# Input transposes moved from the tensor engine to SBUF-to-SBUF block DMAs plus 32×32 vector-engine transposes

A Trainium2 kernel in raw Bass, reviewed for correctness before it was run.

## The reference

~~~python
import numpy as np
import jax
import jax.numpy as jnp
def _softmax(x, axis=-1):
    return jax.nn.softmax(x, axis=axis)
def _gelu(x):
    return jax.nn.gelu(x, approximate=True)
def _silu(x):
    return jax.nn.silu(x)
def _sigmoid(x):
    return jax.nn.sigmoid(x)
def _layernorm(x, axis=-1, eps=1e-05):
    m = jnp.mean(x, axis=axis, keepdims=True)
    v = jnp.var(x, axis=axis, keepdims=True)
    return (x - m) / jnp.sqrt(v + eps)
def _scatter_add(tgt, idx, src, axis=0):
    return tgt.at[idx].add(src)
def _segment_sum(src, seg, n):
    return jax.ops.segment_sum(src, seg, n)
kernel_name = 'mk_cond_resid_d1_seqx_r2_372cbf'
def setup_inputs(seed: int=0):
    np.random.seed(seed)
    _w = jnp.asarray
    def _rec_inputs():
        import jax
        import jax.numpy as jnp
        _rk = jax.random.key(seed)
        x = -0.0003929 + 0.9999 * jax.random.normal(jax.random.fold_in(_rk, 1), (128, 128, 512), jnp.float32)
        _lenS = 128 - jax.random.randint(jax.random.fold_in(_rk, 7), (128,), 0, max(1, 128 // 4) + 1, jnp.int32)
        _lenS2 = 128 - jax.random.randint(jax.random.fold_in(_rk, 8), (128,), 0, max(1, 128 // 4) + 1, jnp.int32)
        cond_1024 = 0.00782532 + 1.00527 * jax.random.normal(jax.random.fold_in(_rk, 11), (128, 512), jnp.float32)
        return (x, cond_1024)
    x, cond_1024 = _rec_inputs()
    def _L0_cond_setup():
        import jax, jax.numpy as jnp
        import numpy as np
        EPS = 1e-08
        key = jax.random.key(seed)
        ks = jax.random.split(key, 8)
        B, S, D, H = (8, 1024, 512, 512)
        scale = 1.0 / np.sqrt(D)
        return {'input_seq': jax.random.normal(ks[0], (B, S, D), dtype=jnp.float32), 'initial_hidden': jax.random.normal(ks[1], (B, H), dtype=jnp.float32), 'W_f': jax.random.normal(ks[2], (H, D), dtype=jnp.float32) * scale, 'b_f': jnp.zeros((H,), dtype=jnp.float32), 'W_i': jax.random.normal(ks[3], (H, D), dtype=jnp.float32) * scale, 'b_i': jnp.zeros((H,), dtype=jnp.float32), 'W_h': jax.random.normal(ks[4], (H, D), dtype=jnp.float32) * scale, 'b_h': jnp.zeros((H,), dtype=jnp.float32)}
    _L0_cond_all = _L0_cond_setup()
    _L0_cond_in = {k: v for k, v in _L0_cond_all.items() if k in ('W_f', 'b_f', 'W_i', 'b_i', 'W_h', 'b_h')}
    del _L0_cond_all
    return {'x': x, 'cond_1024': cond_1024, 'L0_cond_W_f': _L0_cond_in['W_f'], 'L0_cond_b_f': _L0_cond_in['b_f'], 'L0_cond_W_i': _L0_cond_in['W_i'], 'L0_cond_b_i': _L0_cond_in['b_i'], 'L0_cond_W_h': _L0_cond_in['W_h'], 'L0_cond_b_h': _L0_cond_in['b_h']}
def reference(x, cond_1024, L0_cond_W_f, L0_cond_b_f, L0_cond_W_i, L0_cond_b_i, L0_cond_W_h, L0_cond_b_h):
    import jax
    import jax.numpy as jnp
    def _L0_cond_ref(input_seq, initial_hidden, W_f, b_f, W_i, b_i, W_h, b_h):
        import jax, jax.numpy as jnp
        import numpy as np
        EPS = 1e-08
        forget_gate = jax.nn.sigmoid(jnp.einsum('bsd,hd->bsh', input_seq, W_f) + b_f)
        input_gate = jax.nn.sigmoid(jnp.einsum('bsd,hd->bsh', input_seq, W_i) + b_i)
        gate_sum = forget_gate + input_gate + EPS
        forget_norm = forget_gate / gate_sum
        input_norm = input_gate / gate_sum
        candidate = jnp.einsum('bsd,hd->bsh', input_seq, W_h) + b_h
        new_info = input_norm * candidate
        log_ret = jnp.log(forget_norm + EPS)
        log_cumprod = jnp.cumsum(log_ret, axis=1)
        B, _, H = log_cumprod.shape
        padded = jnp.concatenate([jnp.zeros((B, 1, H), dtype=log_cumprod.dtype), log_cumprod], axis=1)
        scaling = jnp.exp(log_cumprod[:, -1:, :] - padded[:, :-1, :])
        hidden = jnp.cumsum(scaling * new_info, axis=1)
        hidden = hidden + jnp.exp(log_cumprod) * initial_hidden[:, None, :]
        return hidden
    x = x + _L0_cond_ref(x, cond_1024, L0_cond_W_f, L0_cond_b_f, L0_cond_W_i, L0_cond_b_i, L0_cond_W_h, L0_cond_b_h)
    return x
_drawn_inputs = setup_inputs
def setup_inputs(seed=0):
    import zlib
    import numpy as np
    out = dict(_drawn_inputs(seed))
    spreads = {'L0_cond_b_f': (0.0, 2.0), 'L0_cond_b_i': (0.0, 2.0), 'L0_cond_b_h': (0.0, 2.0)}
    factors = {'L0_cond_W_f': 3.734, 'L0_cond_W_i': 3.713}
    for name, (base, spread) in spreads.items():
        noise = np.random.default_rng([zlib.crc32(name.encode()), seed]).standard_normal(out[name].shape)
        drawn = base * np.exp(spread * noise) if base else spread * noise
        out[name] = jnp.asarray(drawn.astype(out[name].dtype))
    for name, factor in factors.items():
        out[name] = (out[name] * factor).astype(out[name].dtype)
    return out
~~~

## The kernel before

This version passed the check below.

~~~python
from contextlib import ExitStack
import concourse.bass as bass
from concourse import mybir
P = 128
F32 = mybir.dt.float32
F32R = mybir.dt.float32r
ALU = mybir.AluOpType
ACT = mybir.ActivationFunctionType
BATCH, TIME, DIM = 128, 128, 512
HIDDEN = 512
GB = 4
GROUPS = BATCH // GB
TOK = GB * TIME
KC = DIM // P
HC = HIDDEN // P
PAD = TIME + 1
SLOTS = 4
EPS = 1e-8
FORGET, INPUT, CAND = range(3)
assert TIME == P and TOK == 512 and GROUPS % SLOTS == 0 and KC == HC == GB == 4
def build(nc, x, cond, w_f, b_f, w_i, b_i, w_h, b_h, out):
    ctx = ExitStack()
    with ctx:
        def sb(name, shape, dt=F32):
            return ctx.enter_context(nc.sbuf_tensor(name, shape, dt))
        def bank(name):
            return ctx.enter_context(nc.psum_tensor(name, [P, TOK], F32))
        def sem(name):
            return ctx.enter_context(nc.semaphore(name))
        x_tile = [sb(f"x_tile{s}", [P, GB, DIM]) for s in range(SLOTS)]
        xt_high = [sb(f"xt_high{s}", [P, KC, TOK], F32R) for s in range(2)]
        xt_low = [sb(f"xt_low{s}", [P, KC, TOK], F32R) for s in range(2)]
        wt_high = sb("wt_high", [P, 3, KC, HIDDEN], F32R)
        wt_low = sb("wt_low", [P, 3, KC, HIDDEN], F32R)
        forget = sb("forget", [P, HC, TOK])
        inp = sb("inp", [P, HC, TOK])
        norm = sb("norm", [P, HC, TOK])
        info = sb("info", [P, HC, TOK])
        log_ret = sb("log_ret", [P, HC, GB * PAD])
        cum_log = sb("cum_log", [P, HC, GB * PAD])
        decay = sb("decay", [P, HC, TOK])
        scaled = sb("scaled", [P, HC, TOK])
        keep_pad = sb("keep_pad", [P, GB * PAD])
        keep = sb("keep", [P, TOK])
        ident = sb("ident", [P, P])
        eps = sb("eps", [P, 1])
        cond_rows = sb("cond_rows", [BATCH, HIDDEN])
        cond_t = sb("cond_t", [P, HC, BATCH])
        cond_group = sb("cond_group", [P, HC, GB])
        bias_rows = sb("bias_rows", [3 * HC, P])
        bias = sb("bias", [P, 3 * HC])
        last_decay = x_tile[GROUPS % SLOTS]
        w_rows = [forget, inp, norm]
        logit_bank = [[bank(f"logits{s}_{k}") for k in range(3)] for s in range(2)]
        xt_bank = bank("xt_bank")
        ht_bank = bank("ht_bank")
        w_banks = [*logit_bank[1], ht_bank]
        first_banks = [xt_bank, *logit_bank[0]]
        last_banks = [ht_bank, *logit_bank[0]]
        x_loaded = [sem(f"x_loaded{s}") for s in range(SLOTS)]
        stored = [sem(f"stored{s}") for s in range(SLOTS)]
        last_stored = [sem(f"last_stored{b}") for b in range(GB)]
        w_loaded = [sem(f"w_loaded{h}") for h in range(HC)]
        small_loaded = [sem("bias_loaded"), sem("cond_loaded")]
        consts_zeroed = sem("consts_zeroed")
        ident_ready = sem("ident_ready")
        consts_ready = sem("consts_ready")
        small_transposed = sem("small_transposed")
        small_ready = sem("small_ready")
        w_transposed = sem("w_transposed")
        w_high_ready = sem("w_high_ready")
        w_low_ready = sem("w_low_ready")
        xt_ready = sem("xt_ready")
        x_high_ready = sem("x_high_ready")
        x_low_ready = sem("x_low_ready")
        logits_ready = [sem(f"logits_ready{k}") for k in range(3)]
        forget_ready = sem("forget_ready")
        input_ready = sem("input_ready")
        gate_sum_ready = sem("gate_sum_ready")
        cand_gated = sem("cand_gated")
        log_sum_ready = sem("log_sum_ready")
        recip_ready = sem("recip_ready")
        forget_normed = sem("forget_normed")
        info_ready = sem("info_ready")
        log_ret_ready = sem("log_ret_ready")
        cum_log_ready = sem("cum_log_ready")
        scaling_ready = sem("scaling_ready")
        cond_group_ready = sem("cond_group_ready")
        info_scaled = sem("info_scaled")
        info_summed = sem("info_summed")
        hidden_ready = sem("hidden_ready")
        ht_ready = sem("ht_ready")
        out_ready = sem("out_ready")
        def quarters(it, k, more=0):
            return it * (4 * SLOTS) + (4 * k + more)
        def decay_of(last_group):
            return last_decay if last_group else decay
        def seg(t, h):
            return t[:, h, :].rearrange("p (b s) -> p b s", s=PAD)
        block = ctx.enter_context(nc.Block())
        @block.sync
        def _(sp):
            def load(it, k):
                s = k % SLOTS
                first = it * (SLOTS * GB) + k * GB
                sp.dma_start(
                    x_tile[s][:, :, :], x[bass.ds(first, GB), :, :].rearrange("b s d -> s b d")
                ).then_inc(x_loaded[s], 16)
            def store(it, k):
                s = k % SLOTS
                first = it * (SLOTS * GB) + k * GB
                sp.wait_ge(out_ready, quarters(it, k, 4))
                sp.dma_start(
                    out[bass.ds(first, GB), :, :].rearrange("b s d -> s b d"), x_tile[s][:, :, :]
                ).then_inc(stored[s], 16)
            def store_last(it, k):
                for b in range(GB):
                    sp.wait_ge(out_ready, quarters(it, k, b + 1))
                    sp.dma_start(
                        out[GB * (it * SLOTS + k) + b, :, :], x_tile[k % SLOTS][:, b, :]
                    ).then_inc(last_stored[b], 16)
            def period(it, k, more):
                store(it, k - 1)
                if more:
                    sp.wait_ge(stored[(k - 1) % SLOTS], it * 16 + 16 * ((k - 1) // SLOTS + 1))
                    load(it, k + SLOTS - 1)
            def load_weights(h):
                for rows, w in zip(w_rows, (w_f, w_i, w_h)):
                    sp.dma_start(
                        rows[:, h, :], w[h * P : (h + 1) * P, :]
                    ).then_inc(w_loaded[h], 16)
            load_weights(0)
            load(0, 0)
            for k, b in enumerate((b_f, b_i, b_h)):
                sp.dma_start(
                    bias_rows[k * HC : (k + 1) * HC, :], b.rearrange("(c p) -> c p", p=P)
                ).then_inc(small_loaded[0], 16)
            for h in range(1, HC):
                load_weights(h)
            sp.dma_start(cond_rows[:, :], cond).then_inc(small_loaded[1], 16)
            for k in range(1, SLOTS):
                load(0, k)
            with sp.Fori(0, GROUPS // SLOTS - 1) as it:
                for k in range(1, SLOTS + 1):
                    period(it, k, True)
            for k in range(1, SLOTS):
                period(GROUPS // SLOTS - 1, k, False)
            store_last(GROUPS // SLOTS - 1, SLOTS - 1)
            for s in range(SLOTS):
                sp.wait_ge(stored[s], 16 * (GROUPS // SLOTS - (s == SLOTS - 1)))
            for b in range(GB):
                sp.wait_ge(last_stored[b], 16)
        @block.gpsimd
        def _(pool):
            nc.gpsimd.memset(ident[:, :], 0.0).then_inc(consts_zeroed, 1)
            pool.wait_ge(consts_zeroed, 1)
            nc.gpsimd.affine_select(
                out=ident[:, :], in_=ident[:, :], compare_op=ALU.not_equal, fill=1.0,
                base=0, pattern=[[-1, P]], channel_multiplier=1,
            ).then_inc(ident_ready, 1)
            def sum_gates(it, k, h, first=False):
                pool.wait_ge(input_ready, quarters(it, k, h + 1))
                if not first:
                    pool.wait_ge(info_ready, quarters(it, k, h - 3))
                nc.gpsimd.tensor_tensor(
                    norm[:, h, :], forget[:, h, :], inp[:, h, :], ALU.add
                ).then_inc(gate_sum_ready, 1)
            def take_cond(it, k, first=False):
                if first:
                    pool.wait_ge(small_ready, 2)
                else:
                    pool.wait_ge(hidden_ready, quarters(it, k))
                nc.gpsimd.tensor_copy(
                    cond_group[:, :, :], cond_t[:, :, bass.ds(it * (SLOTS * GB) + k * GB, GB)]
                ).then_inc(cond_group_ready, 1)
            def period(it, k, first=False):
                sum_gates(it, k, 0, first)
                sum_gates(it, k, 1, first)
                take_cond(it, k, first)
                sum_gates(it, k, 2, first)
                sum_gates(it, k, 3, first)
            period(0, 0, first=True)
            with pool.Fori(0, GROUPS // SLOTS - 1) as it:
                for k in range(1, SLOTS + 1):
                    period(it, k)
            for k in range(1, SLOTS):
                period(GROUPS // SLOTS - 1, k)
        @block.scalar
        def _(act):
            def split_high(it, k, c, source=xt_bank):
                act.wait_ge(xt_ready, quarters(it, k, c + 1))
                nc.scalar.copy(xt_high[k % 2][:, c, :], source[:, :]).then_inc(x_high_ready, 1)
            def recurrence(it, k, split, chunks=range(HC), last_group=False):
                decay = decay_of(last_group)
                nc.scalar.preload_act_table_set("natural_log_exp_and_others")
                for h in chunks:
                    act.wait_ge(gate_sum_ready, quarters(it, k, h + 1))
                    nc.scalar.activation(
                        norm[:, h, :], norm[:, h, :], ACT.Ln, bias=eps[:, 0:1]
                    ).then_inc(log_sum_ready, 1)
                for h in chunks:
                    act.wait_ge(log_sum_ready, quarters(it, k, h + 1))
                    nc.scalar.activation(
                        norm[:, h, :], norm[:, h, :], ACT.Exp, scale=-1.0
                    ).then_inc(recip_ready, 1)
                if split:
                    split_high(it, k + 2, 0)
                for h in chunks:
                    act.wait_ge(forget_normed, quarters(it, k, h + 1))
                    nc.scalar.activation(
                        seg(log_ret, h)[:, :, 1:PAD],
                        forget[:, h, :].rearrange("p (b s) -> p b s", s=TIME),
                        ACT.Ln, bias=eps[:, 0:1],
                    ).then_inc(log_ret_ready, 1)
                if last_group:
                    act.wait_ge(hidden_ready, quarters(it, k))
                    act.wait_ge(stored[GROUPS % SLOTS], 16 * (GROUPS // SLOTS))
                else:
                    act.wait_ge(ht_ready, quarters(it, k))
                for h in chunks:
                    act.wait_ge(cum_log_ready, quarters(it, k, h + 1))
                    cum = seg(cum_log, h)
                    nc.scalar.activation(
                        decay[:, h, :].rearrange("p (b s) -> p b s", s=TIME), cum[:, :, 1:PAD], ACT.Exp
                    )
                    for b in range(GB):
                        last = nc.scalar.activation(
                            scaled[:, h, b * TIME : (b + 1) * TIME], cum[:, b, 0:TIME],
                            ACT.Exp, bias=cum[:, b, TIME:PAD], scale=-1.0,
                        )
                    last.then_inc(scaling_ready, 1)
                    if split and h == 1:
                        split_high(it, k + 2, 1)
            def gates(it, k, split, chunks=range(HC)):
                nc.scalar.preload_act_table_set("sigmoid_and_others")
                for h in chunks:
                    for kind, gate, ready in ((FORGET, forget, forget_ready), (INPUT, inp, input_ready)):
                        act.wait_ge(logits_ready[kind], quarters(it, k, h + 1))
                        nc.scalar.activation(
                            gate[:, h, :], logit_bank[h % 2][kind][:, :], ACT.Sigmoid,
                            bias=bias[:, kind * HC + h : kind * HC + h + 1],
                        ).then_inc(ready, 1)
                    if split and h in (1, 2):
                        split_high(it, k + 1, h + 1)
            def weights_high(h):
                for kind in range(3):
                    n = 3 * h + kind
                    act.wait_ge(w_transposed, n + 1)
                    nc.scalar.copy(
                        wt_high[:, kind, :, h * P : (h + 1) * P],
                        w_banks[n % len(w_banks)][:, :].rearrange("p (c u) -> p c u", u=P),
                    ).then_inc(w_high_ready, 1)
            weights_high(0)
            for c in range(KC):
                split_high(0, 0, c, first_banks[c])
            weights_high(1)
            act.wait_ge(small_transposed, 1)
            nc.scalar.copy(bias[:, :], logit_bank[0][CAND][:, 0 : 3 * HC]).then_inc(small_ready, 1)
            weights_high(2)
            weights_high(3)
            act.wait_ge(small_transposed, 2)
            nc.scalar.copy(cond_t[:, :, :], xt_bank[:, :]).then_inc(small_ready, 1)
            for c in range(2):
                split_high(0, 1, c)
            act.wait_ge(small_ready, 1)
            act.wait_ge(consts_ready, 4)
            act.wait_ge(w_transposed, 3 * HC)
            gates(0, 0, True)
            with act.Fori(0, GROUPS // SLOTS - 1) as it:
                for k in range(1, SLOTS + 1):
                    recurrence(it, k - 1, True)
                    gates(it, k, True)
            last_it = GROUPS // SLOTS - 1
            for k in range(1, SLOTS - 1):
                recurrence(last_it, k - 1, True)
                gates(last_it, k, True)
            recurrence(last_it, SLOTS - 2, False)
            for chunks in ((0, 1), (2, 3)):
                gates(last_it, SLOTS - 1, False, chunks)
                recurrence(last_it, SLOTS - 1, False, chunks, last_group=True)
        @block.vector
        def _(dve):
            def split_low(it, k, c, source=xt_bank):
                dve.wait_ge(x_high_ready, quarters(it, k, c + 1))
                nc.vector.tensor_tensor(
                    xt_low[k % 2][:, c, :], source[:, :], xt_high[k % 2][:, c, :].bitcast(F32),
                    ALU.subtract,
                ).then_inc(x_low_ready, 1)
            def gate_candidate(it, k, h):
                dve.wait_ge(input_ready, quarters(it, k, h + 1))
                dve.wait_ge(logits_ready[CAND], quarters(it, k, h + 1))
                nc.vector.scalar_tensor_tensor(
                    info[:, h, :], logit_bank[h % 2][CAND][:, :],
                    bias[:, CAND * HC + h : CAND * HC + h + 1], inp[:, h, :], ALU.add, ALU.mult,
                ).then_inc(cand_gated, 1)
            def norm_forget(it, k, h):
                dve.wait_ge(recip_ready, quarters(it, k, h + 1))
                nc.vector.tensor_tensor(
                    forget[:, h, :], forget[:, h, :], norm[:, h, :], ALU.mult
                ).then_inc(forget_normed, 1)
            def norm_info(it, k, h):
                dve.wait_ge(cand_gated, quarters(it, k, h + 1))
                nc.vector.tensor_tensor(
                    info[:, h, :], info[:, h, :], norm[:, h, :], ALU.mult
                ).then_inc(info_ready, 1)
            def sum_logs(it, k, h):
                dve.wait_ge(log_ret_ready, quarters(it, k, h + 1))
                nc.vector.tensor_tensor_scan(
                    cum_log[:, h, :], keep_pad[:, :], log_ret[:, h, :], 0.0, ALU.mult, ALU.add
                ).then_inc(cum_log_ready, 1)
            def scale_info(it, k, h):
                dve.wait_ge(scaling_ready, quarters(it, k, h + 1))
                dve.wait_ge(info_ready, quarters(it, k, h + 1))
                nc.vector.tensor_tensor(
                    info[:, h, :], info[:, h, :], scaled[:, h, :], ALU.mult
                ).then_inc(info_scaled, 1)
            def sum_info(it, k, h):
                dve.wait_ge(info_scaled, quarters(it, k, h + 1))
                nc.vector.tensor_tensor_scan(
                    scaled[:, h, :], keep[:, :], info[:, h, :], 0.0, ALU.mult, ALU.add
                ).then_inc(info_summed, 1)
            def add_initial(it, k, h, last_group=False):
                decay = decay_of(last_group)
                dve.wait_ge(info_summed, quarters(it, k, h + 1))
                for b in range(GB):
                    t = slice(b * TIME, (b + 1) * TIME)
                    last = nc.vector.scalar_tensor_tensor(
                        decay[:, h, t], decay[:, h, t], cond_group[:, h, b : b + 1],
                        scaled[:, h, t], ALU.mult, ALU.add,
                    )
                last.then_inc(hidden_ready, 1)
            def add_x(it, k, b, source=ht_bank):
                dve.wait_ge(ht_ready, quarters(it, k, b + 1))
                nc.vector.tensor_tensor(
                    x_tile[k % SLOTS][:, b, :], source[:, :], x_tile[k % SLOTS][:, b, :], ALU.add
                ).then_inc(out_ready, 1)
            def period(it, k, split=True, last=False):
                for h in range(HC):
                    norm_forget(it, k - 1, h)
                if split:
                    split_low(it, k + 1, 0)
                for h in range(HC):
                    norm_info(it, k - 1, h)
                    sum_logs(it, k - 1, h)
                dve.wait_ge(cond_group_ready, it * SLOTS + k)
                scale_info(it, k - 1, 0)
                scale_info(it, k - 1, 1)
                if split:
                    split_low(it, k + 1, 1)
                sum_info(it, k - 1, 0)
                sum_info(it, k - 1, 1)
                add_initial(it, k - 1, 0)
                scale_info(it, k - 1, 2)
                add_initial(it, k - 1, 1)
                sum_info(it, k - 1, 2)
                scale_info(it, k - 1, 3)
                gate_candidate(it, k, 0)
                sum_info(it, k - 1, 3)
                add_initial(it, k - 1, 2)
                add_initial(it, k - 1, 3)
                gate_candidate(it, k, 1)
                if last:
                    half_recurrence(it, k, 0, (0, 1, 2, 3))
                    half_recurrence(it, k, 2, ())
                    return
                if split:
                    split_low(it, k + 1, 2)
                gate_candidate(it, k, 2)
                if split:
                    split_low(it, k + 1, 3)
                add_x(it, k - 1, 0)
                add_x(it, k - 1, 1)
                add_x(it, k - 1, 2)
                gate_candidate(it, k, 3)
                add_x(it, k - 1, 3)
            def half_recurrence(it, k, h, added):
                added = iter(added)
                def add_next():
                    for b in added:
                        add_x(it, k - 1, b)
                        return
                norm_forget(it, k, h)
                norm_forget(it, k, h + 1)
                for n in (h, h + 1):
                    if h:
                        gate_candidate(it, k, n)
                    sum_logs(it, k, n)
                for n in (h, h + 1):
                    norm_info(it, k, n)
                    add_next()
                dve.wait_ge(cond_group_ready, it * SLOTS + (k + 1))
                for n in (h, h + 1):
                    scale_info(it, k, n)
                    sum_info(it, k, n)
                    add_initial(it, k, n, last_group=True)
                    add_next()
            nc.vector.memset(keep_pad[:, :], 1.0).then_inc(consts_ready, 1)
            nc.vector.memset(keep[:, :], 1.0).then_inc(consts_ready, 1)
            nc.vector.memset(eps[:, :], EPS).then_inc(consts_ready, 1)
            nc.vector.memset(
                log_ret[:, :, :].rearrange("p h (b s) -> p (h b) s", s=PAD)[:, :, 0:1], 0.0
            ).then_inc(consts_ready, 1)
            dve.wait_ge(consts_ready, 2)
            nc.vector.memset(
                keep_pad[:, :].rearrange("p (b s) -> p b s", s=PAD)[:, :, 0:1], 0.0
            ).then_inc(consts_ready, 1)
            nc.vector.memset(
                keep[:, :].rearrange("p (b s) -> p b s", s=TIME)[:, :, 0:1], 0.0
            ).then_inc(consts_ready, 1)
            def weights_low(h):
                for kind in range(3):
                    n = 3 * h + kind
                    dve.wait_ge(w_high_ready, n + 1)
                    w = (slice(None), kind, slice(None), slice(h * P, (h + 1) * P))
                    nc.vector.tensor_tensor(
                        wt_low[w], w_banks[n % len(w_banks)][:, :].rearrange("p (c u) -> p c u", u=P),
                        wt_high[w].bitcast(F32), ALU.subtract,
                    ).then_inc(w_low_ready, 1)
            weights_low(0)
            for c in range(KC):
                split_low(0, 0, c, first_banks[c])
            for h in range(1, HC):
                weights_low(h)
            for c in range(2):
                split_low(0, 1, c)
            dve.wait_ge(consts_ready, 6)
            dve.wait_ge(small_ready, 1)
            gate_candidate(0, 0, 0)
            gate_candidate(0, 0, 1)
            split_low(0, 1, 2)
            gate_candidate(0, 0, 2)
            split_low(0, 1, 3)
            gate_candidate(0, 0, 3)
            with dve.Fori(0, GROUPS // SLOTS - 1) as it:
                for k in range(1, SLOTS + 1):
                    period(it, k)
            last_it = GROUPS // SLOTS - 1
            period(last_it, 1)
            period(last_it, 2)
            period(last_it, 3, split=False, last=True)
            for b in range(GB):
                add_x(last_it, SLOTS - 1, b, last_banks[b])
        @block.tensor
        def _(pe):
            def transpose_x(it, k, c, into=xt_bank):
                if c == 0:
                    pe.wait_ge(x_loaded[k % SLOTS], it * 16 + 16 * (k // SLOTS + 1))
                if k:
                    pe.wait_ge(x_low_ready, quarters(it, k, c))
                for b in range(GB):
                    last = nc.tensor.transpose(
                        into[:, b * TIME : (b + 1) * TIME],
                        x_tile[k % SLOTS][:, b, c * P : (c + 1) * P], ident[:, :],
                    )
                last.then_inc(xt_ready, 1)
            def transpose_hidden(it, k, b):
                if b == 0:
                    pe.wait_ge(hidden_ready, quarters(it, k, HC))
                if b:
                    pe.wait_ge(out_ready, quarters(it, k, b))
                for h in range(HC):
                    last = nc.tensor.transpose(
                        ht_bank[:, h * P : (h + 1) * P],
                        decay[:, h, b * TIME : (b + 1) * TIME], ident[:, :],
                    )
                last.then_inc(ht_ready, 1)
            def project(it, k, h, kind, first=False, part=(0, 1, 2, 3)):
                if h == 0 and kind == FORGET:
                    pe.wait_ge(x_low_ready, quarters(it, k, KC))
                if first and h == 0:
                    pe.wait_ge(w_low_ready, kind + 1)
                if first and h == 1:
                    pe.wait_ge(w_low_ready, 3 * HC)
                if part[0] == 0 and (not first or h >= 2):
                    freed = (forget_ready, input_ready, cand_gated)[kind]
                    pe.wait_ge(freed, quarters(it, k, h - 1))
                high, low = xt_high[k % 2], xt_low[k % 2]
                units = slice(h * P, (h + 1) * P)
                for c in part:
                    for n, (w, xt) in enumerate(((wt_high, high), (wt_high, low), (wt_low, high))):
                        last = nc.tensor.matmul(
                            logit_bank[h % 2][kind][:, :], w[:, kind, c, units], xt[:, c, :],
                            start=c == 0 and n == 0, stop=c == KC - 1 and n == 2,
                        )
                if part[-1] == KC - 1:
                    last.then_inc(logits_ready[kind], 1)
            def period(it, k, split=True):
                for h in range(HC):
                    project(it, k, h, FORGET)
                    if split and h != 1:
                        transpose_x(it, k + 1, h)
                    if h == 3:
                        transpose_hidden(it, k - 1, 0)
                    project(it, k, h, INPUT)
                    if h == 3:
                        transpose_hidden(it, k - 1, 1)
                        project(it, k, h, CAND, part=(0, 1))
                        transpose_hidden(it, k - 1, 2)
                        project(it, k, h, CAND, part=(2, 3))
                        transpose_hidden(it, k - 1, 3)
                    else:
                        project(it, k, h, CAND)
                    if split and h == 0:
                        transpose_x(it, k + 1, 1)
            def transpose_weights(h):
                pe.wait_ge(w_loaded[h], 48)
                for kind in range(3):
                    n = 3 * h + kind
                    if n >= len(w_banks):
                        pe.wait_ge(w_low_ready, n - len(w_banks) + 1)
                    for c in range(KC):
                        last = nc.tensor.transpose(
                            w_banks[n % len(w_banks)][:, c * P : (c + 1) * P],
                            w_rows[kind][:, h, c * P : (c + 1) * P], ident[:, :],
                        )
                    last.then_inc(w_transposed, 1)
            pe.wait_ge(ident_ready, 1)
            transpose_weights(0)
            for c in range(KC):
                transpose_x(0, 0, c, first_banks[c])
            transpose_weights(1)
            pe.wait_ge(x_low_ready, KC)
            pe.wait_ge(small_loaded[0], 48)
            nc.tensor.transpose(
                logit_bank[0][CAND][:, 0 : 3 * HC], bias_rows[:, :], ident[0 : 3 * HC, 0 : 3 * HC]
            ).then_inc(small_transposed, 1)
            project(0, 0, 0, FORGET, first=True)
            transpose_weights(2)
            project(0, 0, 0, INPUT, first=True)
            transpose_weights(3)
            pe.wait_ge(small_loaded[1], 16)
            for h in range(HC):
                last = nc.tensor.transpose(
                    xt_bank[:, h * BATCH : (h + 1) * BATCH],
                    cond_rows[:, h * P : (h + 1) * P], ident[:, :],
                )
            last.then_inc(small_transposed, 1)
            pe.wait_ge(small_ready, 1)
            project(0, 0, 0, CAND, first=True)
            pe.wait_ge(small_ready, 2)
            transpose_x(0, 1, 0)
            for h in range(1, HC):
                project(0, 0, h, FORGET, first=True)
                transpose_x(0, 1, h)
                project(0, 0, h, INPUT, first=True)
                project(0, 0, h, CAND, first=True)
            with pe.Fori(0, GROUPS // SLOTS - 1) as it:
                for k in range(1, SLOTS + 1):
                    period(it, k)
            last_it = GROUPS // SLOTS - 1
            period(last_it, 1)
            period(last_it, 2)
            k = SLOTS - 1
            for h in range(2):
                for kind in (FORGET, INPUT, CAND):
                    project(last_it, k, h, kind)
            for h in range(2, HC):
                project(last_it, k, h, FORGET)
                transpose_hidden(last_it, k - 1, 2 * h - 4)
                project(last_it, k, h, INPUT)
                transpose_hidden(last_it, k - 1, 2 * h - 3)
            for h in range(2, HC):
                project(last_it, k, h, CAND)
            pe.wait_ge(cand_gated, quarters(last_it, k, HC))
            pe.wait_ge(out_ready, quarters(last_it, k))
            for h in range(HC):
                if h >= HC - 2:
                    pe.wait_ge(hidden_ready, quarters(last_it, k, h + 1))
                elif h == 0:
                    pe.wait_ge(hidden_ready, quarters(last_it, k, HC - 2))
                for b in range(GB):
                    last = nc.tensor.transpose(
                        last_banks[b][:, h * P : (h + 1) * P],
                        last_decay[:, h, b * TIME : (b + 1) * TIME], ident[:, :],
                    )
                    if h == HC - 1:
                        last.then_inc(ht_ready, 1)
_INS = ["x", "cond_1024", "L0_cond_W_f", "L0_cond_b_f", "L0_cond_W_i", "L0_cond_b_i", "L0_cond_W_h", "L0_cond_b_h"]
def kernel(**inputs):
    import numpy as _np
    import concourse.bacc as _bacc
    from concourse import mybir as _mybir
    from concourse.bass_utils import run_bass_kernel_spmd as _run
    nc = _bacc.Bacc("TRN2", target_bir_lowering=False, num_devices=1)
    arrays, args = {}, []
    for name in _INS:
        a = _np.ascontiguousarray(inputs[name])
        arrays[f"in_{name}_dram"] = a
        args.append(nc.dram_tensor(f"in_{name}_dram", a.shape, _mybir.dt.from_np(a.dtype), kind="ExternalInput").ap())
    args.append(nc.dram_tensor("out_0_dram", (BATCH, TIME, DIM), F32, kind="ExternalOutput").ap())
    build(nc, *args)
    r = _run(nc, [arrays], core_ids=[0])
    return r.results[0]["out_0_dram"]
~~~

## The change

For every group after the first, the change takes the transposes of x off the tensor engine so that it is left with projections and hidden-state transposes. The sync engine moves 32×32 blocks of the loaded tile into a double-buffered `x_blocks`, placing each block where it belongs in the transposed tile. The vector engine then transposes inside the blocks into `xt_bank`, and the high/low split continues as before. The cond transpose moves to a logits bank, and a new wait in `split_high` replaces the ordering that the tensor engine's own queue used to give.

~~~diff
--- before.py
+++ after.py
@@ -12,8 +12,9 @@
 GROUPS = BATCH // GB
 TOK = GB * TIME
 KC = DIM // P
 HC = HIDDEN // P
+SQ = 32
 PAD = TIME + 1
 SLOTS = 4
 EPS = 1e-8
 FORGET, INPUT, CAND = range(3)
@@ -27,8 +28,9 @@
             return ctx.enter_context(nc.psum_tensor(name, [P, TOK], F32))
         def sem(name):
             return ctx.enter_context(nc.semaphore(name))
         x_tile = [sb(f"x_tile{s}", [P, GB, DIM]) for s in range(SLOTS)]
+        x_blocks = [sb(f"x_blocks{s}", [P, GB * KC, TIME]) for s in range(2)]
         xt_high = [sb(f"xt_high{s}", [P, KC, TOK], F32R) for s in range(2)]
         xt_low = [sb(f"xt_low{s}", [P, KC, TOK], F32R) for s in range(2)]
         wt_high = sb("wt_high", [P, 3, KC, HIDDEN], F32R)
         wt_low = sb("wt_low", [P, 3, KC, HIDDEN], F32R)
@@ -59,8 +61,9 @@
         last_banks = [ht_bank, *logit_bank[0]]
         x_loaded = [sem(f"x_loaded{s}") for s in range(SLOTS)]
         stored = [sem(f"stored{s}") for s in range(SLOTS)]
         last_stored = [sem(f"last_stored{b}") for b in range(GB)]
+        blocks_loaded = [sem(f"blocks_loaded{s}") for s in range(2)]
         w_loaded = [sem(f"w_loaded{h}") for h in range(HC)]
         small_loaded = [sem("bias_loaded"), sem("cond_loaded")]
         consts_zeroed = sem("consts_zeroed")
         ident_ready = sem("ident_ready")
@@ -105,8 +108,18 @@
                 first = it * (SLOTS * GB) + k * GB
                 sp.dma_start(
                     x_tile[s][:, :, :], x[bass.ds(first, GB), :, :].rearrange("b s d -> s b d")
                 ).then_inc(x_loaded[s], 16)
+            def move_blocks(it, k):
+                rows = x_tile[k % SLOTS][:, :, :].rearrange("s b (c a d) -> s (b c) a d", c=KC, d=SQ)
+                blocks = x_blocks[k % 2]
+                sp.wait_ge(x_loaded[k % SLOTS], it * 16 + 16 * (k // SLOTS + 1))
+                for a in range(P // SQ):
+                    for t in range(TIME // SQ):
+                        sp.dma_start(
+                            blocks[a * SQ : (a + 1) * SQ, :, t * SQ : (t + 1) * SQ],
+                            rows[t * SQ : (t + 1) * SQ, :, a, :],
+                        ).then_inc(blocks_loaded[k % 2], 16)
             def store(it, k):
                 s = k % SLOTS
                 first = it * (SLOTS * GB) + k * GB
                 sp.wait_ge(out_ready, quarters(it, k, 4))
@@ -119,8 +132,10 @@
                     sp.dma_start(
                         out[GB * (it * SLOTS + k) + b, :, :], x_tile[k % SLOTS][:, b, :]
                     ).then_inc(last_stored[b], 16)
             def period(it, k, more):
+                if more or k < SLOTS - 2:
+                    move_blocks(it, k + 2)
                 store(it, k - 1)
                 if more:
                     sp.wait_ge(stored[(k - 1) % SLOTS], it * 16 + 16 * ((k - 1) // SLOTS + 1))
                     load(it, k + SLOTS - 1)
@@ -137,10 +152,14 @@
                 ).then_inc(small_loaded[0], 16)
             for h in range(1, HC):
                 load_weights(h)
             sp.dma_start(cond_rows[:, :], cond).then_inc(small_loaded[1], 16)
-            for k in range(1, SLOTS):
+            load(0, 1)
+            move_blocks(0, 1)
+            for k in range(2, SLOTS):
                 load(0, k)
+            move_blocks(0, 2)
+            sp.wait_ge(xt_ready, 2 * KC)
             with sp.Fori(0, GROUPS // SLOTS - 1) as it:
                 for k in range(1, SLOTS + 1):
                     period(it, k, True)
             for k in range(1, SLOTS):
@@ -187,8 +206,10 @@
                 period(GROUPS // SLOTS - 1, k)
         @block.scalar
         def _(act):
             def split_high(it, k, c, source=xt_bank):
+                if c == 0 and k >= 2:
+                    act.wait_ge(logits_ready[CAND], quarters(it, k - 1))
                 act.wait_ge(xt_ready, quarters(it, k, c + 1))
                 nc.scalar.copy(xt_high[k % 2][:, c, :], source[:, :]).then_inc(x_high_ready, 1)
             def recurrence(it, k, split, chunks=range(HC), last_group=False):
                 decay = decay_of(last_group)
@@ -239,10 +260,12 @@
                         nc.scalar.activation(
                             gate[:, h, :], logit_bank[h % 2][kind][:, :], ACT.Sigmoid,
                             bias=bias[:, kind * HC + h : kind * HC + h + 1],
                         ).then_inc(ready, 1)
-                    if split and h in (1, 2):
-                        split_high(it, k + 1, h + 1)
+                        if split and h == 3 and kind == FORGET:
+                            split_high(it, k + 1, 3)
+                    if split and h == 2:
+                        split_high(it, k + 1, 2)
             def weights_high(h):
                 for kind in range(3):
                     n = 3 * h + kind
                     act.wait_ge(w_transposed, n + 1)
@@ -258,9 +281,9 @@
             nc.scalar.copy(bias[:, :], logit_bank[0][CAND][:, 0 : 3 * HC]).then_inc(small_ready, 1)
             weights_high(2)
             weights_high(3)
             act.wait_ge(small_transposed, 2)
-            nc.scalar.copy(cond_t[:, :, :], xt_bank[:, :]).then_inc(small_ready, 1)
+            nc.scalar.copy(cond_t[:, :, :], logit_bank[0][CAND][:, :]).then_inc(small_ready, 1)
             for c in range(2):
                 split_high(0, 1, c)
             act.wait_ge(small_ready, 1)
             act.wait_ge(consts_ready, 4)
@@ -279,14 +302,28 @@
                 gates(last_it, SLOTS - 1, False, chunks)
                 recurrence(last_it, SLOTS - 1, False, chunks, last_group=True)
         @block.vector
         def _(dve):
-            def split_low(it, k, c, source=xt_bank):
+            def transpose_x(it, k, c):
+                if c == 0:
+                    n = 16 * (P // SQ) * (TIME // SQ)
+                    dve.wait_ge(blocks_loaded[k % 2], it * (2 * n) + n * ((k + 1) // 2))
+                dve.wait_ge(x_low_ready, quarters(it, k, c))
+                nc.vector.transpose(
+                    xt_bank[:, :].rearrange("p (b s) -> p b s", s=TIME),
+                    x_blocks[k % 2][:, :, :].rearrange("p (b c) s -> p b c s", c=KC)[:, :, c, :],
+                ).then_inc(xt_ready, 1)
+            def split_low(it, k, c, source=xt_bank, after=True):
                 dve.wait_ge(x_high_ready, quarters(it, k, c + 1))
                 nc.vector.tensor_tensor(
                     xt_low[k % 2][:, c, :], source[:, :], xt_high[k % 2][:, c, :].bitcast(F32),
                     ALU.subtract,
                 ).then_inc(x_low_ready, 1)
+                if after:
+                    if c < KC - 1:
+                        transpose_x(it, k, c + 1)
+                    else:
+                        transpose_x(it, k + 1, 0)
             def gate_candidate(it, k, h):
                 dve.wait_ge(input_ready, quarters(it, k, h + 1))
                 dve.wait_ge(logits_ready[CAND], quarters(it, k, h + 1))
                 nc.vector.scalar_tensor_tensor(
@@ -333,9 +370,9 @@
                 dve.wait_ge(ht_ready, quarters(it, k, b + 1))
                 nc.vector.tensor_tensor(
                     x_tile[k % SLOTS][:, b, :], source[:, :], x_tile[k % SLOTS][:, b, :], ALU.add
                 ).then_inc(out_ready, 1)
-            def period(it, k, split=True, last=False):
+            def period(it, k, split=True, last=False, more=True):
                 for h in range(HC):
                     norm_forget(it, k - 1, h)
                 if split:
                     split_low(it, k + 1, 0)
@@ -344,32 +381,30 @@
                     sum_logs(it, k - 1, h)
                 dve.wait_ge(cond_group_ready, it * SLOTS + k)
                 scale_info(it, k - 1, 0)
                 scale_info(it, k - 1, 1)
-                if split:
-                    split_low(it, k + 1, 1)
                 sum_info(it, k - 1, 0)
                 sum_info(it, k - 1, 1)
                 add_initial(it, k - 1, 0)
                 scale_info(it, k - 1, 2)
                 add_initial(it, k - 1, 1)
+                gate_candidate(it, k, 0)
                 sum_info(it, k - 1, 2)
                 scale_info(it, k - 1, 3)
-                gate_candidate(it, k, 0)
                 sum_info(it, k - 1, 3)
                 add_initial(it, k - 1, 2)
                 add_initial(it, k - 1, 3)
+                if split:
+                    split_low(it, k + 1, 1)
                 gate_candidate(it, k, 1)
                 if last:
                     half_recurrence(it, k, 0, (0, 1, 2, 3))
                     half_recurrence(it, k, 2, ())
                     return
-                if split:
-                    split_low(it, k + 1, 2)
                 gate_candidate(it, k, 2)
-                if split:
-                    split_low(it, k + 1, 3)
+                split_low(it, k + 1, 2)
                 add_x(it, k - 1, 0)
+                split_low(it, k + 1, 3, after=more)
                 add_x(it, k - 1, 1)
                 add_x(it, k - 1, 2)
                 gate_candidate(it, k, 3)
                 add_x(it, k - 1, 3)
@@ -417,11 +452,12 @@
                         wt_high[w].bitcast(F32), ALU.subtract,
                     ).then_inc(w_low_ready, 1)
             weights_low(0)
             for c in range(KC):
-                split_low(0, 0, c, first_banks[c])
+                split_low(0, 0, c, first_banks[c], after=False)
             for h in range(1, HC):
                 weights_low(h)
+            transpose_x(0, 1, 0)
             for c in range(2):
                 split_low(0, 1, c)
             dve.wait_ge(consts_ready, 6)
             dve.wait_ge(small_ready, 1)
@@ -435,23 +471,19 @@
                 for k in range(1, SLOTS + 1):
                     period(it, k)
             last_it = GROUPS // SLOTS - 1
             period(last_it, 1)
-            period(last_it, 2)
+            period(last_it, 2, more=False)
             period(last_it, 3, split=False, last=True)
             for b in range(GB):
                 add_x(last_it, SLOTS - 1, b, last_banks[b])
         @block.tensor
         def _(pe):
-            def transpose_x(it, k, c, into=xt_bank):
-                if c == 0:
-                    pe.wait_ge(x_loaded[k % SLOTS], it * 16 + 16 * (k // SLOTS + 1))
-                if k:
-                    pe.wait_ge(x_low_ready, quarters(it, k, c))
+            def transpose_first_x(c):
                 for b in range(GB):
                     last = nc.tensor.transpose(
-                        into[:, b * TIME : (b + 1) * TIME],
-                        x_tile[k % SLOTS][:, b, c * P : (c + 1) * P], ident[:, :],
+                        first_banks[c][:, b * TIME : (b + 1) * TIME],
+                        x_tile[0][:, b, c * P : (c + 1) * P], ident[:, :],
                     )
                 last.then_inc(xt_ready, 1)
             def transpose_hidden(it, k, b):
                 if b == 0:
@@ -483,13 +515,11 @@
                             start=c == 0 and n == 0, stop=c == KC - 1 and n == 2,
                         )
                 if part[-1] == KC - 1:
                     last.then_inc(logits_ready[kind], 1)
-            def period(it, k, split=True):
+            def period(it, k):
                 for h in range(HC):
                     project(it, k, h, FORGET)
-                    if split and h != 1:
-                        transpose_x(it, k + 1, h)
                     if h == 3:
                         transpose_hidden(it, k - 1, 0)
                     project(it, k, h, INPUT)
                     if h == 3:
@@ -499,10 +529,8 @@
                         project(it, k, h, CAND, part=(2, 3))
                         transpose_hidden(it, k - 1, 3)
                     else:
                         project(it, k, h, CAND)
-                    if split and h == 0:
-                        transpose_x(it, k + 1, 1)
             def transpose_weights(h):
                 pe.wait_ge(w_loaded[h], 48)
                 for kind in range(3):
                     n = 3 * h + kind
@@ -515,10 +543,11 @@
                         )
                     last.then_inc(w_transposed, 1)
             pe.wait_ge(ident_ready, 1)
             transpose_weights(0)
+            pe.wait_ge(x_loaded[0], 16)
             for c in range(KC):
-                transpose_x(0, 0, c, first_banks[c])
+                transpose_first_x(c)
             transpose_weights(1)
             pe.wait_ge(x_low_ready, KC)
             pe.wait_ge(small_loaded[0], 48)
             nc.tensor.transpose(
@@ -528,21 +557,19 @@
             transpose_weights(2)
             project(0, 0, 0, INPUT, first=True)
             transpose_weights(3)
             pe.wait_ge(small_loaded[1], 16)
+            pe.wait_ge(small_ready, 1)
             for h in range(HC):
                 last = nc.tensor.transpose(
-                    xt_bank[:, h * BATCH : (h + 1) * BATCH],
+                    logit_bank[0][CAND][:, h * BATCH : (h + 1) * BATCH],
                     cond_rows[:, h * P : (h + 1) * P], ident[:, :],
                 )
             last.then_inc(small_transposed, 1)
-            pe.wait_ge(small_ready, 1)
+            pe.wait_ge(small_ready, 2)
             project(0, 0, 0, CAND, first=True)
-            pe.wait_ge(small_ready, 2)
-            transpose_x(0, 1, 0)
             for h in range(1, HC):
                 project(0, 0, h, FORGET, first=True)
-                transpose_x(0, 1, h)
                 project(0, 0, h, INPUT, first=True)
                 project(0, 0, h, CAND, first=True)
             with pe.Fori(0, GROUPS // SLOTS - 1) as it:
                 for k in range(1, SLOTS + 1):
~~~

## The check

The check is the build for the chip, then a run in the instruction-level simulator with its race detector on. The run must end, and the outputs must be finite and agree with the reference within bounds. The ways it can end:

A. it passes
B. a data race: two accesses to the same memory (SBUF, PSUM or DRAM) that nothing orders, a PSUM bank conflict among them
C. a semaphore race: a wait that different increments can meet, or an increment or clear that is not ordered with a wait and can change what the wait sees
D. deadlock or hang: instructions wait on each other for ever, whether the build finds the cycle, the simulator stops, or the run times out
E. NaN or inf turns up in an output or on the way
F. wrong values: finite, but they differ from the reference by more than the check allows
G. a read of memory that was never written or still holds another tile's data, or an access out of bounds
H. the build refuses the kernel: no space, an operand or instruction that the hardware rules do not allow, or a check of the builder such as low-precision accumulation
I. the chip stops the program with an error

## The review, before the run

Below, g is the absolute group, 4·it+k.

**Layout.** `move_blocks` sends x[t·32+i, b, c·128+a·32+d] to `blocks[a·32+i, (b c), t·32+d]`. Merging `(b c)` is legal: the b step of 512 equals 4 × the c step of 128. Transposing each 32×32 block in place gives partition a·32+d, column t·32+i, which is xt[p, b·128+s]. The 16 DMAs write disjoint regions covering all of `x_blocks`, so nothing unwritten is read. Partitions come from dim 0, and the last dim is contiguous.

**`blocks_loaded` counts.** Each group adds 16 DMAs × 16 = 256. The wait is `it * (2 * n) + n * ((k + 1) // 2)`. That is 256·(g+1)/2 for odd g and 256·g/2 for even g, matching moves 1,3,5… and 2,4,6…. The preamble moves groups 1 and 2, the loop moves 3 to 30, and `k < SLOTS - 2` moves 31. `after=more` with `more=False` stops a transpose of group 32.

**Reuse of `x_blocks` and its semaphore.** Move g+2 is issued in SP period g, after period g−1 waited for `out_ready` of group g−2. On the vector engine, `add_x(g-2, 3)` follows `split_low(g, 3)`. That instruction waited on ACT, which waited for the `xt_ready` of the last transpose of g. Readers are therefore finished, and two moves on one semaphore never overlap. Move 3 is covered by `sp.wait_ge(xt_ready, 2 * KC)`.

**`x_tile`.** `move_blocks` waits on `x_loaded`. Load g+2 was issued one SP period earlier, so this wait cannot starve. The in-place `add_x` comes after the vector wait on `blocks_loaded`, so the DMA reads are done. Writing `last_decay` into slot 0 still waits for `stored`.

**`xt_high` / `xt_low` reuse.** Tensor-queue order formerly protected these. Now `split_high` at c == 0 waits for `logits_ready[CAND]` ≥ 4(g−1), meaning groups 0..g−2 are fully projected. CAND h=3 is the last matmul of each such group. `xt_low` inherits the order through `x_high_ready`. Every c == 0 call with k ≥ 2 comes from `recurrence`; groups 0 and 1 use fresh buffers.

**`xt_bank`.** The cycle is vector transpose, ACT copy, vector subtract, then the next transpose behind `x_low_ready`. No two engines touch it together. `xt_ready` gets four increments from the tensor engine, then vector ones. The first vector one follows `x_low_ready` ≥ 4, so the sources are ordered.

**`logit_bank[0][CAND]` in the preamble.** The order is x quarter 3, `x_low_ready` ≥ 4, bias, `small_ready` 1, cond, `small_ready` 2, projection. Each reuse has its wait.

**Deadlock.** In vector period g, `split_low(g+1, 0)` needs ACT's copy in `recurrence(g-1)`. That needs CAND of g−1, which needs `add_x(g-2, 1)` from the period before. `split_low(g+1, 1)` needs `split_high(g+1, 1)`, issued before `gates(g)`. Quarters 2 and 3 match the ACT copies at h=2 and after FORGET h=3. The final transpose of g+2 needs a move that SP issues before `store(g-1)`. CAND h=3 of g needs `add_x(g-1, 1)`, which waits on nothing later. No cycle was found. The earlier `gate_candidate(it, k, 0)` overwrites `info[:, 0]` only after `add_initial(…, 0)` waited for `info_summed`.

**Space.** The tensors add to about 206,100 bytes per partition, `x_blocks` being 16,384 of them. The Trainium skill's SBUF page gives about 208 KiB usable, or 212,992 bytes, so it fits with under 7 KiB left. Only two semaphores are added.

**Numerics.** The transpose only moves fp32 values, so the split and the three-term product are unchanged. The vector engine may write 4-byte elements to PSUM under the PSUM page of the Trainium skill.

**Least trusted place.** `nc.vector.transpose` is used on fp32 with three-dimensional patterns and a PSUM destination. The VectorE page of the Trainium skill lists this path as going to SBUF, so a builder restriction is conceivable. The shapes match, and both 128 and 512 are multiples of 32.

Chances: A 77%, B 4%, C 2%, D 4%, E 1%, F 4%, G 1%, H 6%, I 1%.

Forecast: A.

## The result

The version passed the check.

## An earlier try

An earlier version of this change failed with a data race:

~~~text
RaceCondition: Single-core race (core 0)
WRITE(xt_bank) without proper synchronization with prior op READ(xt_bank) which is DVE instruction #10, but this WRITE is only synchronized with DVE instructions through #2.
Prior Instruction I-1184 : DVE TensorTensor wait:S[x_high_ready]>=1 out=[dt.float32r@xt_low0_set:[[2048, 128], [1, 512]]] in=[dt.float32@xt_bank_set:[[512, 128], [1, 512]], dt.float32@xt_high0_set:[[2048, 128], [1, 512]]] op=AluOpType.subtract  update:S[x_low_ready]++1
Current Instruction I-1192 : DVE StreamTranspose wait:S[blocks_loaded1]>=256 out=[dt.float32@xt_bank_set:[[512, 128], [1, 512]]] in=[dt.float32@x_blocks1_set:[[2048, 128], [512, 4], [1, 128]]]  update:S[xt_ready]++1
~~~

From that version to this one:

~~~diff
--- before.py
+++ after.py
@@ -153,9 +153,10 @@
             for h in range(1, HC):
                 load_weights(h)
             sp.dma_start(cond_rows[:, :], cond).then_inc(small_loaded[1], 16)
-            for k in range(1, SLOTS):
+            load(0, 1)
+            move_blocks(0, 1)
+            for k in range(2, SLOTS):
                 load(0, k)
-            move_blocks(0, 1)
             move_blocks(0, 2)
             sp.wait_ge(xt_ready, 2 * KC)
             with sp.Fori(0, GROUPS // SLOTS - 1) as it:
@@ -306,6 +307,7 @@
                 if c == 0:
                     n = 16 * (P // SQ) * (TIME // SQ)
                     dve.wait_ge(blocks_loaded[k % 2], it * (2 * n) + n * ((k + 1) // 2))
+                dve.wait_ge(x_low_ready, quarters(it, k, c))
                 nc.vector.transpose(
                     xt_bank[:, :].rearrange("p (b s) -> p b s", s=TIME),
                     x_blocks[k % 2][:, :, :].rearrange("p (b c) s -> p b c s", c=KC)[:, :, c, :],
@@ -451,9 +453,10 @@
                     ).then_inc(w_low_ready, 1)
             weights_low(0)
             for c in range(KC):
-                split_low(0, 0, c, first_banks[c], after=c == KC - 1)
+                split_low(0, 0, c, first_banks[c], after=False)
             for h in range(1, HC):
                 weights_low(h)
+            transpose_x(0, 1, 0)
             for c in range(2):
                 split_low(0, 1, c)
             dve.wait_ge(consts_ready, 6)
~~~

## Why

**Vector engine against itself on `xt_bank`.** This is the one place where a run decides. In the earlier try the chunk-0 transpose waited only on `blocks_loaded`, and later chunks had no wait of their own.

The message names the pair. The prior reader waits for `x_high_ready` ≥ 1 and writes `xt_low0`, so it is `split_low(0, 0, 0)`. Six memsets and three `weights_low(0)` instructions come before it, which makes it vector instruction #10. The writer waits for `blocks_loaded1` ≥ 256 and reads `x_blocks1`, so it is `transpose_x(0, 1, 0)`. Both run on the vector engine, yet the detector accepted order only through #2, which fits `dve.wait_ge(consts_ready, 2)`. Program order on one engine did not count.

The fix is `dve.wait_ge(x_low_ready, quarters(it, k, c))`. With c = 0 it asks for all four subtracts of the previous group: 4 for group 1. With c > 0 it also asks for the c subtracts already made of this group. Only `split_low` increments `x_low_ready`. Each subtract had itself waited for `x_high_ready`, so the ACT copy of the same bank is covered too.

The same revision moved `transpose_x(0, 1, 0)` behind `weights_low`. That move alone may order the reported pair. The tensor engine waits for `x_low_ready` ≥ KC before `transpose_weights(2)`, and that reaches the vector engine through `w_transposed` and `w_high_ready`. In the main loop `split_low` issues the next transpose directly, and only the new wait orders the two: the `blocks_loaded` wait at chunk 0 does not cover the subtract. A version with just one of the two edits was not run. Nor does the evidence show whether moving `move_blocks(0, 1)` earlier mattered for correctness.

**`xt_high` reuse.** Group g overwrites the buffer of group g−2. ACT now waits with `act.wait_ge(logits_ready[CAND], quarters(it, k - 1))`, which is 4(g−1): every CAND quarter of groups 0 to g−2. Of the logits of g−2, its gates wait only for FORGET and INPUT. The transpose feeding chunk 0 of g is issued before `gate_candidate` 3 of g−2. Without this line the copy could overwrite data that the CAND h=3 matmuls of g−2 still read (not run).

**`x_blocks` and its semaphores.** Sixteen DMAs of 16 give 256 per group, and the vector engine waits for the full total: 256, 512 and so on for each parity. The next move on a parity is issued only after its readers are done. In the loop, `store` waits for `out_ready`; the last `add_x` behind it follows the last chunk's `x_high_ready` wait, which follows that chunk's transpose. The first loop move, of group 3, has no earlier store, so `sp.wait_ge(xt_ready, 2 * KC)` stands in: 4 tensor-engine increments plus 4 of group 1. Without it, `x_blocks[1]` could be refilled during group 1's transposes (not run).

**End of the sequence.** The last moved group is 31. `period(last_it, 2, more=False)` stops a transpose of a group 32 whose blocks never arrive, on which the vector engine would wait for ever (not run).

**Values.** Block (t, a) goes to partitions 32a.. and columns 32t.., and the 32×32 transpose finishes the job. Matching outputs confirm the layout, and the builder accepted the transpose into PSUM. About 206,100 bytes per partition also fitted.

## On a chip

The simulator accepted an fp32 vector-engine transpose whose output is in PSUM; the VectorE page cited in the review lists that transpose as going to SBUF, while the PSUM page allows 4-byte vector writes, so nothing shown settles this form on a chip. Whether the sixteen small DMAs per group are fast enough to help is likewise not shown.

## The review in hindsight

The forecast was right. The deciding step was "then the next transpose behind `x_low_ready`", together with "The first vector one follows `x_low_ready` ≥ 4": that is the very wait the earlier, failing version lacked. The `xt_high` paragraph also found the replacement for the lost tensor-queue order and counted it correctly.

One real weakness is the reason given for `xt_bank`: "No two engines touch it together." That argues across engines, while the hazard the earlier run hit was one vector instruction writing what an earlier vector instruction was still allowed to be reading. The sentence before it held the closing fact, but the review did not say that same-engine order needs a semaphore here.

Its doubt about `nc.vector.transpose` into PSUM was reasonable and was answered by the build and run. The byte sum and the `blocks_loaded` counts hold up when recomputed.

## What to carry to other kernels

When a stage moves from one engine to another, check the new engine against its own earlier instructions too: in raw code with manual semaphores, the race detector did not take vector program order as ordering a write after a read. List what the old engine's queue ordered for free, such as buffer reuse two groups later, and find an explicit wait for each item. For many DMAs on one semaphore, wait for the full total and make sure the next batch cannot start before that wait's readers are done.
